# A change to a kernel

A Trainium2 kernel in raw Bass. Each change is traced through the code before it is run; then its result is given, and at the end why.

## The inputs

From the reference program:

~~~python
kernel_name = 'mk_gnn_resnorm_d4_gnn_r8_18ac4e'
~~~

The reference program's inputs, by name, type and shape:

~~~text
x: float32 [6250, 96]
src: int32 [206250]
dst: int32 [206250]
edge_attr_32: float32 [206250, 32]
L0_gnn_qW: float32 [96, 96]
L0_gnn_kW: float32 [96, 96]
L0_gnn_vW: float32 [96, 96]
L1_gnn_We: float32 [32, 96]
L1_gnn_be: float32 [96]
L1_gnn_W1: float32 [96, 96]
L1_gnn_b1: float32 [96]
L1_gnn_W2: float32 [96, 96]
L1_gnn_b2: float32 [96]
L1_gnn_gamma: float32 [96]
L1_gnn_beta: float32 [96]
L2_gnn_W1_msg: float32 [96, 96]
L2_gnn_W1_edge: float32 [32, 96]
L2_gnn_W1_root: float32 [96, 96]
L2_gnn_b1: float32 [96]
L2_gnn_W2_msg: float32 [96, 96]
L2_gnn_W2_edge: float32 [32, 96]
L2_gnn_W2_root: float32 [96, 96]
L2_gnn_b2: float32 [96]
L3_gnn_W: float32 [96, 96]
L3_gnn_att_src: float32 [96]
L3_gnn_att_dst: float32 [96]
L3_gnn_bias: float32 [96]
~~~

## The kernel

This version passes the check below. Parts that the changes do not touch are left out, as marked.

~~~python
from contextlib import ExitStack
import numpy as np
import concourse.bass as bass
from concourse import mybir
F32 = mybir.dt.float32
BF16 = mybir.dt.bfloat16
I32 = mybir.dt.int32
U16 = mybir.dt.uint16
ALU = mybir.AluOpType
ACT = mybir.ActivationFunctionType
AX_X = mybir.AxisListType.X
P = 128
K = 4
U = 4
CH = P * K
G = 7
HEADS = 4
# ... lines 18 to 30 left out
        self.sem, self.names = sem, list(names)
# ... lines 32 to 34 left out
    def wait(self, eng, name, it, back=0):
# ... lines 36 to 52 left out
def build(nc, t, n_nodes, n_edges, D, DE):
# ... lines 54 to 58 left out
    DH = D // HEADS
    PAY = D + HEADS
# ... lines 61 to 73 left out
    DN = D + 1
    NTL = NCH * K
    assert NTL <= 4 * 512
    assert TROW % P == 0 and D % HEADS == 0 and NT <= P and CH == 512
# ... lines 78 to 84 left out
    scan_out0 = scratch("scan_out0", (EP0, PAY))
# ... lines 86 to 95 left out
    def bcast_row(ap1d, parts, n):
        return ap1d.rearrange("(a n) -> a n", a=1).to_broadcast([parts, n])
    with ExitStack() as top:
# ... lines 99 to 145 left out
            def sem(self, n):
                if self.group and not n.startswith("g"):
                    key = f"{self.group}_{n}"
                    if key not in group_sems:
                        group_sems[key] = top.enter_context(nc.semaphore(key))
                    self.used.append(group_sems[key])
                    return group_sems[key]
                return self.ctx.enter_context(nc.semaphore(f"{self.name}_{n}"))
# ... lines 154 to 308 left out
        def dve_layernorm(e, V, it, y, d, sq, s1, s2, out, y_step, act, out_free=lambda: None):
# ... lines 310 to 314 left out
            V.give(e.tensor_tensor(d, y, s1[:, :].unsqueeze(2).to_broadcast([P, G, D]), ALU.subtract), "ln_cent")
# ... lines 316 to 323 left out
            V.give(e.tensor_tensor(out, d, s1[:, :].unsqueeze(2).to_broadcast([P, G, D]), ALU.mult), "ln_out")
# ... lines 325 to 333 left out
        with Phase("n1", group="node") as ph:
# ... lines 335 to 346 left out
            with nc.Block() as block:
# ... lines 348 to 369 left out
                def _(e):
                    def body(it):
                        T.wait(e, "tr", it)
                        A.give(e.activation(xT[:, :], TP[0:D, 0:G * P], ACT.Copy), "xT")
                        for i in range(3):
# ... lines 375 to 379 left out
                            e.activation(tab[i][:, 0:4, :], O[i][:, 0, :].rearrange("p (g c) -> p g c", c=P)[:, :, 0:D], ACT.Copy)
                            A.give(e.activation(tab[i][:, 4:G, :], O[i][:, 1, :].rearrange("p (g c) -> p g c", c=P)[:, 0:G - 4, 0:D], ACT.Copy), f"o{i}")
# ... lines 382 to 396 left out
        with Phase("sort", group="prep") as ph:
# ... lines 398 to 420 left out
            with nc.Block() as block:
# ... lines 422 to 458 left out
                def _(e):
                    for n, k in enumerate(LV):
                        for h in range(2):
                            e.wait_ge(s_fwd, 2 * n + h + 1)
                            _, hi = pairs(TP, h * HC, HC, 1 << n)
                            e.activation(upper[:, h, :].rearrange("p (b y) -> p b y", y=1 << n), hi, ACT.Copy, scale=-1.0).then_inc(s_up, 1)
                        e.wait_ge(s_back, 2 * n + 1)
                        if n < PB - 1:
                            e.activation(low[:, :], BP[:, 0:HC], ACT.Copy, scale=sign[:, n + 1:n + 2]).then_inc(s_low, 1)
                        else:
                            e.activation(low[:, :], BP[:, 0:HC], ACT.Copy).then_inc(s_low, 1)
                    turned = S2[1][:, :].rearrange("q (p c) -> q c p", c=CHI)
                    for h in range(2):
                        e.wait_ge(s_last, h + 1)
                        cs = slice(h * CHI // 2, (h + 1) * CHI // 2)
                        e.activation(turned[:, cs, :], TP[:, h * HC:(h + 1) * HC].rearrange("q (c p) -> q c p", p=P), ACT.Copy).then_inc(s_turn, 1)
                @block.vector
                def _(e):
# ... lines 477 to 563 left out
                    e.tensor_tensor(rel_b[:, :].rearrange("p (c e) -> p c e", e=P), by_tile, by_tile[:, :, 0:1].to_broadcast([P, CHI, P]),
# ... lines 565 to 584 left out
            junk2 = ph.sb("junk2", [P, CH])
            in_row = ph.sb("in_row", [P, NT])
            upto = ph.sb("upto", [P, NT])
            firsts_ps = ph.ps("firsts_ps", [P, 512])
            s_ld, s_first, s_pe, s_le, s_row, s_cnt, s_f = (ph.sem(n) for n in ("ld", "first", "pe", "le", "row", "cnt", "f"))
            s_g = row_got
            with nc.Block() as block:
                @block.sync
                def _(e):
                    with nc.allow_non_contiguous_dma(reason="one element of each row"):
                        e.dma_start(first_i[:, :], src_lin.rearrange("(a r c) -> a r c", a=1, c=CH)[:, :, 0:1]
                                    .rearrange("a r c -> a (r c)"), allow_slow_non_contiguous=True).then_inc(s_ld, 16)
                @block.tensor
                def _(e):
                    e.wait_ge(s_first, 1)
                    e.matmul(firsts_ps[:, 0:NCH0], ones_f[:, :], first_f[:, :], start=True, stop=True).then_inc(s_pe, 1)
                @block.gpsimd
                def _(e):
                    for q in range(NT):
                        e.wait_ge(s_row, q // G + 1)
                        if q >= G:
                            e.wait_ge(s_cnt, q - G + 1)
                        e.indirect_dma_start(got_i[:, q % G, :], None, src_rows,
                                             bass.IndirectOffsetOnAxis(row_i[:, q:q + 1], axis=0)).then_inc(s_g[q % G], 16)
                @block.vector
                def _(e):
                    e.wait_ge(s_ld, 16)
                    e.tensor_copy(first_f[:, :], first_i[:, :]).then_inc(s_first, 1)
                    e.wait_ge(s_pe, 1)
                    e.tensor_copy(firsts[:, :], firsts_ps[:, 0:NCH0]).then_inc(s_first, 1)
                    e.wait_ge(s_first, 2)
                    def rows_of(i):
                        for q in range(i * G, (i + 1) * G):
                            ins = e.tensor_scalar(junk[:, :], firsts[:, :], node_q[:, q:q + 1], 0.0, ALU.is_le, ALU.add, accum_out=rows_le[:, q:q + 1])
                            ins.then_inc(s_le, 1)
                            e.wait_ge(s_le, 2 * i + q + 1)
                        at = slice(i * G, (i + 1) * G)
                        e.tensor_scalar(row_f[:, at], rows_le[:, at], -1.0, 0.0, ALU.add, ALU.max).then_inc(s_le, 1)
                        e.wait_ge(s_le, 2 * i + (i + 1) * G + 1)
                        e.tensor_scalar(row_i[:, at], row_f[:, at], 1.0, None, ALU.mult).then_inc(s_row, 1)
                        e.nop().then_inc(s_le, 1)
                    def count(i):
                        for q in range(i * G, (i + 1) * G):
                            e.wait_ge(s_g[q % G], 16 * (NG + i + 1))
                            if q > 0:
                                e.wait_ge(s_cnt, q)
                            e.tensor_scalar(junk2[:, :], got_i[:, q % G, :], node_q[:, q:q + 1], 0.0, ALU.is_le, ALU.add,
                                            accum_out=in_row[:, q:q + 1]).then_inc(s_cnt, 1)
                    rows_of(0)
                    for i in range(1, NG):
                        rows_of(i)
                        count(i - 1)
                    count(NG - 1)
                    e.wait_ge(s_cnt, NT)
                    e.scalar_tensor_tensor(upto[:, :], row_f[:, :], float(CH), in_row[:, :], ALU.mult, ALU.add).then_inc(s_f, 1)
                    e.wait_ge(s_f, 1)
                    e.tensor_scalar(end0_idx[:, :], upto[:, :], -1.0, 0.0, ALU.add, ALU.max).then_inc(s_f, 1)
                    e.wait_ge(s_f, 2)
        with Phase("e0", group="edge") as ph:
            dst_c = dst0_cols
            pick = [ph.sb(f"pick{s}", [P, K, P]) for s in range(2)]
            rel = [ph.sb(f"rel{u}", [P, CH], BF16) for u in range(U)]
            keep = [ph.sb(f"keep{u}", [1, CH], BF16) for u in range(U)]
            window = [ph.sb(f"window{u}", [P, K, D]) for u in range(U)]
            got = [ph.sb(f"got{u}", [P, K, 2 * D]) for u in range(U)]
            prod = ph.sb("prod", [P, K, D])
            score = [ph.sb(f"score{s}", [P, K, HEADS]) for s in range(2)]
            pay = [ph.sb(f"pay{s}", [P, K, PAY]) for s in range(2)]
            msg = [ph.sb(f"msg{s}", [PAY, CH]) for s in range(2)]
            run = [ph.sb(f"run{s}", [PAY, CH]) for s in range(2)]
            out = [ph.sb(f"out{u}", [P, K, PAY]) for u in range(U)]
            Q = [ph.ps(f"Q{s}", [P, CH]) for s in range(2)]
            M = [ph.ps(f"M{s}", [P, CH]) for s in range(2)]
            Z = [ph.ps(f"Z{s}", [P, CH]) for s in range(2)]
            B = [ph.ps(f"B{s}", [P, CH]) for s in range(2)]
            s_init = ph.sem("init")
            s_rel = [ph.sem(f"rel{u}") for u in range(U)]
            s_keep = [ph.sem(f"keep{u}") for u in range(U)]
            s_w = [ph.sem(f"w{u}") for u in range(U)]
            s_g = [ph.sem(f"g{u}") for u in range(U)]
# ... lines 665 to 671 stand in the diff
            def after(e, sem, count):
                if count > 0:
                    e.wait_ge(sem, count)
            with nc.Block() as block:
                @block.sync
                def _(e):
                    def store(c):
                        e.wait_ge(a_out, c + 1)
                        e.dma_start(out_c[c], out[c % U][:, :, :].rearrange("p k d -> p (k d)")).then_inc(s_st[c % U], 16)
                    for c in range(NCH0):
                        u = c % U
                        after(e, t_q, c - U + 1)
                        for k in range(K):
                            row = e.value_load(first_row[0:1, c * K + k:c * K + k + 1], min_val=0, max_val=TROW - P)
                            e.dma_start(window[u][:, k, :], q_tab[bass.ds(row, P), :]).then_inc(s_w[u], 16)
                        if c >= U:
                            store(c - U)
                    for c in range(NCH0 - U, NCH0):
                        store(c)
                    for u in range(U):
                        e.wait_ge(s_st[u], 16 * (NCH0 // U))
                @block.gpsimd
                def _(e):
                    for c in range(NCH0):
                        u = c % U
                        after(e, v_pay, c - U + 1)
                        for k in range(K):
                            e.indirect_dma_start(got[u][:, k, :], None, kv_tab,
                                                 bass.IndirectOffsetOnAxis(dst_c[:, c * K + k:c * K + k + 1], axis=0)).then_inc(s_g[u], 16)
                @block.tensor
                def _(e):
                    def queries(c):
                        e.wait_ge(v_pick, c + 1)
                        e.wait_ge(s_w[c % U], 16 * K * (c // U + 1))
                        after(e, v_prod, c - 1)
                        for k in range(K):
                            ins = e.matmul(Q[c % 2][:, k * D:(k + 1) * D], pick[c % 2][:, k, :], window[c % U][:, k, :], start=True, stop=True)
                        ins.then_inc(t_q, 1)
                    def turn_back(c):
                        e.wait_ge(v_scan, c + 1)
                        after(e, a_out, c - 1)
                        for k in range(K):
                            ins = e.transpose(B[c % 2][:, k * PAY:(k + 1) * PAY], run[c % 2][:, k::K], ident[0:PAY, 0:PAY])
                        ins.then_inc(t_back, 1)
                    queries(0)
                    queries(1)
                    for c in range(NCH0):
                        e.wait_ge(s_keep[c % U], 16 * (c // U + 1))
# ... lines 720 to 725 stand in the diff
                        ins.then_inc(t_fwd, 1)
                        if c > 0:
                            turn_back(c - 1)
                        if c + 2 < NCH0:
                            queries(c + 2)
                    turn_back(NCH0 - 1)
                @block.vector
                def _(e):
                    def picks(c):
                        e.wait_ge(s_rel[c % U], 16 * (c // U + 1))
                        after(e, t_q, c - 1)
                        e.tensor_scalar(pick[c % 2][:, :, :].rearrange("p k e -> p (k e)"), rel[c % U][:, :], part_col[:, 0:1], None,
                                        ALU.is_equal).then_inc(v_pick, 1)
                    def scan(c):
                        e.wait_ge(a_msg, c + 1)
                        e.wait_ge(t_z, c + 1)
                        after(e, v_scan, c)
                        after(e, t_back, c - 1)
                        e.tensor_tensor_scan(run[c % 2][:, :], Z[c % 2][0:PAY, :], msg[c % 2][:, :], run[(c + 1) % 2][:, CH - 1:CH],
                                             ALU.mult, ALU.add).then_inc(v_scan, 1)
                    e.memset(run[1][:, :], 0.0).then_inc(s_init, 1)
                    e.wait_ge(s_init, 1)
                    picks(0)
                    picks(1)
                    for c in range(NCH0):
                        s = c % 2
                        e.wait_ge(s_g[c % U], 16 * K * (c // U + 1))
                        e.wait_ge(t_q, c + 1)
                        after(e, v_red, c)
# ... lines 755 to 761 stand in the diff
                                               top_score[:, c * K:(c + 1) * K].unsqueeze(2).to_broadcast([P, K, HEADS]),
                                               ALU.max, ALU.min).then_inc(v_clip, 1)
                        if c + 2 < NCH0:
                            picks(c + 2)
                        if c > 0:
                            scan(c - 1)
# ... lines 768 to 774 stand in the diff
                    def to_out(c):
                        e.wait_ge(t_back, c + 1)
                        if c >= U:
                            e.wait_ge(s_st[c % U], 16 * (c // U))
                        e.activation(out[c % U][:, :, :], B[c % 2][:, 0:K * PAY].rearrange("p (k d) -> p k d", k=K), ACT.Copy).then_inc(a_out, 1)
                    def rows_in(c):
                        after(e, v_pick, c - U + 1)
                        e.dma_start(rel[c % U][:, :], rel_c[c:c + 1].to_broadcast([P, CH])).then_inc(s_rel[c % U], 16)
                        after(e, t_z, c - U + 1)
                        e.dma_start(keep[c % U][:, :], keep_c[c:c + 1]).then_inc(s_keep[c % U], 16)
                    for c in range(U):
                        rows_in(c)
                    for c in range(NCH0):
# ... lines 788 to 794 stand in the diff
                        if c > 0:
                            to_out(c - 1)
                        if c + U < NCH0:
                            rows_in(c + U)
                    to_out(NCH0 - 1)
        with Phase("n2", group="node") as ph:
            agg = [ph.sb(f"agg{s}", [P, G, PAY]) for s in range(2)]
            den = ph.sb("den", [P, G, HEADS])
            y = ph.sb("y", [P, G, D])
            d = ph.sb("d", [P, G, D])
            sq = ph.sb("sq", [P, G, D])
            s1, s2 = ph.sb("s1", [P, G]), ph.sb("s2", [P, G])
            xo = ph.sb("xo", [P, G, D])
            V = ph.steps("V", ["den", "rden", "res", "x2", "y"] + LN + ["keep"])
            A = ph.steps("A", ["ln_std"])
            s_g, s_o = [ph.sem(f"g{s}") for s in range(2)], ph.sem("o")
            with nc.Block() as block:
                @block.gpsimd
                def _(e):
                    for it in range(NG):
                        V.wait(e, "res", it, 2)
                        for g in range(G):
                            e.indirect_dma_start(agg[it % 2][:, g, :], None, scan_out0,
                                                 bass.IndirectOffsetOnAxis(end0_idx[:, it * G + g:it * G + g + 1], axis=0)).then_inc(s_g[it % 2], 16)
                @block.vector
                def _(e):
                    def body(it):
                        acc = agg[it % 2]
                        e.wait_ge(s_g[it % 2], 16 * G * (it // 2 + 1))
                        V.give(e.tensor_scalar(den[:, :, :], acc[:, :, D:PAY], 1e-8, None, ALU.add), "den")
                        V.wait(e, "den", it)
                        V.give(e.reciprocal(den[:, :, :], den[:, :, :]), "rden")
                        V.wait(e, "rden", it)
                        V.give(e.tensor_tensor(y[:, :, :].rearrange("p g (h d) -> p g h d", h=HEADS),
                                               acc[:, :, 0:D].rearrange("p g (h d) -> p g h d", h=HEADS),
                                               den[:, :, :].unsqueeze(3).to_broadcast([P, G, HEADS, DH]), ALU.mult), "res")
                        V.wait(e, "res", it)
                        V.give(e.tensor_tensor(y[:, :, :], y[:, :, :], X[:, bass.ds(it * G, G), :], ALU.add), "x2")
                        V.wait(e, "x2", it)
                        V.give(e.tensor_tensor(y[:, :, :], y[:, :, :], X[:, bass.ds(it * G, G), :], ALU.add), "y")
                        wait_count(e, s_o, it, 16, 0)
                        dve_layernorm(e, V, it, y[:, :, :], d[:, :, :], sq[:, :, :], s1, s2, xo[:, :, :], "y", A)
                        V.give(e.tensor_scalar(X[:, bass.ds(it * G, G), :], xo[:, :, :], 1.0, None, ALU.mult), "keep")
                    loop(e, NG, body)
                @block.scalar
                def _(e):
                    def body(it):
                        act_std(e, A, V, it, s2)
                        V.wait(e, "ln_out", it)
                        e.dma_start(x_tab[bass.ds(it * (G * P), G * P), :].rearrange("(g p) d -> p g d", p=P), xo[:, :, :]).then_inc(s_o, 16)
                    loop(e, NG, body)
                    e.wait_ge(s_o, 16 * NG)
        def edge_pass(name, func, mask_row, op0, op1, edge_w):
            with Phase(name, group="edge") as ph:
                NI = NCH // U
                def turn_back_last(e, part):
                    part(NI, 0)
                idx = [ph.sb(f"idx{u}", [P, K], I32) for u in range(U)]
                got = [ph.sb(f"got{u}", [P, K, D]) for u in range(U)]
                attr = [ph.sb(f"attr{u}", [DE + 1, CH]) for u in range(U)]
                mask = [ph.sb(f"mask{u}", [1, CH], BF16) for u in range(U)]
                emsg = [ph.sb(f"emsg{s}", [P, K, D]) for s in range(2)]
                msg = [ph.sb(f"msg{s}", [D, CH]) for s in range(2)]
                run = [ph.sb(f"run{s}", [D, CH]) for s in range(2)]
                out = [ph.sb(f"out{u}", [P, K, D]) for u in range(U)]
                EA = [ph.ps(f"EA{s}", [P, CH]) for s in range(2)]
                M = [ph.ps(f"M{s}", [P, CH]) for s in range(2)]
                Z = [ph.ps(f"Z{s}", [P, CH]) for s in range(2)]
                B = [ph.ps(f"B{s}", [P, CH]) for s in range(2)]
                s_ix = ph.sem("ix")
                s_init = ph.sem("init")
                s_ld = [ph.sem(f"ld{u}") for u in range(U)]
                s_g = [ph.sem(f"g{u}") for u in range(U)]
                s_st = [ph.sem(f"st{u}") for u in range(U)]
                T = [ph.steps(f"T{u}", ["attr", "fwd", "back"]) for u in range(U)]
                A = [ph.steps(f"A{u}", ["msg", "out"]) for u in range(U)]
                V = [ph.steps(f"V{u}", ["add", "scan"]) for u in range(U)]
                mask_c = mask_row.rearrange("(c e) -> c e", e=CH)
                out_c = scan_out.rearrange("(c p k) d -> c p (k d)", p=P, k=K)
                with nc.Block() as block:
# ... lines 875 to 903 left out
                    def _(e):
# ... lines 905 to 918 left out
                        def step(it, u):
# ... lines 920 to 929 left out
                            A[v].wait(e, "msg", it, back)
# ... lines 931 to 939 left out
                    def _(e):
# ... lines 941 to 944 left out
                        def scan(it, u):
# ... lines 946 to 948 left out
                            A[v].wait(e, "msg", it, back)
# ... lines 950 to 953 left out
                            V[v].give(e.tensor_tensor_scan(run[p][:, :], Z[p][0:D, :], msg[p][:, :], run[q][:, CH - 1:CH], op0, op1), "scan")
# ... lines 955 to 968 left out
                    def _(e):
                        def to_out(it, u):
# ... lines 971 to 973 left out
                            A[v].give(e.activation(out[v][:, :, :], B[v % 2][:, 0:K * D].rearrange("p (k d) -> p k d", k=K), ACT.Copy), "out")
                        def step(it, u):
# ... lines 976 to 978 left out
                            A[u].give(e.activation(msg[u % 2][:, :], M[u % 2][0:D, :], func), "msg")
# ... lines 980 to 997 left out
        class Projection:
# ... lines 999 to 1021 left out
            def scalar(self, e, it):
                self.T.wait(e, "tr", it)
                self.A.give(e.activation(self.xT[:, :], self.TP[0:D, 0:G * P], ACT.Copy), "xT")
                self.T.wait(e, "mm0", it)
                wait_count(e, self.stored, it, 16, 0)
                self.A.give(e.activation(self.tab[:, :, :], self.O[0][:, 0:G * P].rearrange("p (g c) -> p g c", c=P)[:, :, 0:D], ACT.Copy), "tab")
# ... lines 1028 to 1030 left out
            def vector(self, e, it, back):
                self.T.wait(e, "mm1", it, back)
                self.V.give(e.tensor_tensor(R[:, bass.ds((it - back) * G, G), :], self.O[1][:, 0:G * P].rearrange("p (g c) -> p g c", c=P)[:, :, 0:D],
                                            self.bias_row[:, :].unsqueeze(1).to_broadcast([P, G, D]), ALU.add), "root")
        with Phase("n3", group="node") as ph:
# ... lines 1036 to 1050 left out
            with nc.Block() as block:
# ... lines 1052 to 1055 left out
                def _(e):
                    def body(it):
# ... lines 1058 to 1060 left out
                        V.give(e.tensor_tensor(h[:, :, :], agg[:, :, :], flag[:, bass.ds(it * G, G)].unsqueeze(2).to_broadcast([P, G, D]), ALU.mult), "flag")
# ... lines 1062 to 1081 left out
                def _(e):
                    def body(it):
                        T.wait(e, "tr", it)
                        A.give(e.activation(hT[:, :], TP[0:D, 0:G * P], ACT.Copy), "hT")
# ... lines 1086 to 1127 left out
                S = p2.steps("S", ["source"])
# ... lines 1129 to 1172 left out
        edge_pass("e2a", ACT.Copy, neg_row, ALU.add, ALU.max, we["W1_edge"])
        def dve_conv(e, V, it, agg, both, conv):
            at = bass.ds(it * G, G)
            V.give(e.tensor_tensor(both[:, :, :], agg[:, :, :], flag[:, at].unsqueeze(2).to_broadcast([P, G, D]), ALU.mult), "flag")
# ... lines 1177 to 1213 left out
        edge_pass("e2b", ACT.Copy, neg_row, ALU.add, ALU.max, we["W2_edge"])
        with Phase("n6", group="node") as ph:
# ... lines 1216 to 1232 left out
            with nc.Block() as block:
                @block.vector
                def _(e):
                    def scores(it, back):
# ... lines 1237 to 1240 left out
                        H.give(e.tensor_tensor(pr_src[:, :, :], tab[:, :, 0:D], rows["att_src"][:, :].unsqueeze(1).to_broadcast([P, G, D]), ALU.mult), "times_src")
                        H.give(e.tensor_tensor(pr_dst[:, :, :], tab[:, :, 0:D], rows["att_dst"][:, :].unsqueeze(1).to_broadcast([P, G, D]), ALU.mult), "times_dst")
# ... lines 1243 to 1277 left out
                def _(e):
                    def body(it):
                        act_std(e, A, V, it, s2)
                        T.wait(e, "tr", it)
                        AH.give(e.activation(xT[:, :], TP[0:D, 0:G * P], ACT.Copy), "xT")
# ... lines 1283 to 1286 left out
                        AH.give(e.activation(tab[:, :, 0:D], h, ACT.Copy), "h")
                        AH.give(e.activation(R[:, bass.ds(it * G, G), :], h, ACT.Copy), "keep_h")
# ... lines 1289 to 1359 left out
        with Phase("e3", group="edge") as ph:
# ... lines 1361 to 1379 left out
            msg = [ph.sb(f"msg{s}", [DN, CH]) for s in range(2)]
# ... lines 1381 to 1392 left out
            A = [ph.steps(f"A{u}", ["msg", "out"]) for u in range(U)]
            V = [ph.steps(f"V{u}", ["add", "scan"]) for u in range(U)]
            H = ph.steps("H", [f"hold{u}" for u in range(U)] + ["exp"])
# ... lines 1396 to 1407 left out
            with nc.Block() as block:
# ... lines 1409 to 1443 left out
                def _(e):
# ... lines 1445 to 1452 left out
                    def step(it, u):
# ... lines 1454 to 1461 left out
                        A[v].wait(e, "msg", it, back)
# ... lines 1463 to 1467 left out
                    def batch(it):
# ... lines 1469 to 1477 left out
                        H.wait(e, "exp", it)
# ... lines 1479 to 1491 left out
                def _(e):
# ... lines 1493 to 1499 left out
                    for at in (0, 32, 64):
                        e.tensor_copy(sel[at:at + BT, :, :], ident[at:at + BT, at:at + BT].unsqueeze(2).to_broadcast([BT, BT, DN])).then_inc(s_init, 1)
                    e.wait_ge(s_init, 7)
                    def scan(it, u):
# ... lines 1504 to 1506 left out
                        A[v].wait(e, "msg", it, back)
# ... lines 1508 to 1511 left out
                        V[v].give(e.tensor_tensor_scan(run[p][:, :], Z[p][0:DN, :], msg[p][:, :], run[q][:, CH - 1:CH], ALU.mult, ALU.add), "scan")
                    def step(it, u):
# ... lines 1514 to 1517 left out
                        V[u].give(e.tensor_tensor(emsg[u % 2][:, :, :], hold[:, u * K:(u + 1) * K, 0:DN],
                                                  WT[:, u * K:(u + 1) * K].unsqueeze(2).to_broadcast([P, K, DN]), ALU.mult), "add")
# ... lines 1520 to 1524 left out
                    def batch(it):
# ... lines 1526 to 1542 left out
                        VB.give(e.tensor_tensor(z[:, :], rm[:, 0:P], neg_t[:, :], ALU.add), "before")
# ... lines 1544 to 1546 left out
                        H.wait(e, "exp", it)
# ... lines 1548 to 1563 left out
                def _(e):
                    def to_out(it, u):
# ... lines 1566 to 1568 left out
                        A[v].give(e.activation(out[v][:, :, :], B[v % 2][:, 0:K * DN].rearrange("p (k d) -> p k d", k=K), ACT.Copy), "out")
                    def step(it, u):
# ... lines 1571 to 1573 left out
                        A[u].give(e.activation(msg[u % 2][:, :], M[u % 2][0:DN, :], ACT.Copy), "msg")
                        if summed(it, u, 1):
                            to_out(it, u)
                    def body(it):
                        for u in range(U):
# ... lines 1579 to 1582 left out
                            H.give(e.activation(hold[:, u * K:(u + 1) * K, :], got[u][:, :, :], ACT.Copy), f"hold{u}")
                        VB.wait(e, "d", it)
                        H.give(e.activation(wd[:, :, :], wd[:, :, :], ACT.Exp), "exp")
# ... lines 1586 to 1589 left out
        with Phase("n7", group="node") as ph:
# ... lines 1591 to 1605 left out
            bc = lambda ap, n: ap.unsqueeze(2).to_broadcast([P, G, n])
            with nc.Block() as block:
# ... lines 1608 to 1611 left out
                def _(e):
                    def body(it):
# ... lines 1614 to 1636 left out
                        op(e.tensor_tensor(y[:, :, :], d[:, :, :], rows["bias"][:, :].unsqueeze(1).to_broadcast([P, G, D]), ALU.add), "y")
# ... lines 1638 to 1646 left out
                def _(e):
                    def body(it):
                        V.wait(e, "own_exponent", it)
                        A.give(e.activation(em[:, :], m2[:, :], ACT.Exp), "em")
                        A.give(e.activation(es[:, :], z2[:, :], ACT.Exp), "es")
# ... lines 1652 to 1665 left out
    n_nodes, D = x.shape
# ... lines 1667 to 1699 left out
~~~

## The check

Each version is built for the chip and then run in the instruction-level simulator with its race detector on. The run must end, and the outputs must be finite and agree with the reference within bounds. A version can fail by a data race, a semaphore race, a deadlock, NaN or inf, wrong values, a read of memory that it has not written, or a refusal by the build. The simulator fills memory that was never written with NaN and refuses most reads of bytes that still belong to an earlier tile.

## Change 1, to the kernel above

~~~diff
--- before.py
+++ after.py
@@ -665,7 +665,9 @@
             s_st = [ph.sem(f"st{u}") for u in range(U)]
             v_pick, v_prod, v_red, v_clip, v_pay, v_scan = (ph.sem("v_" + n) for n in ("pick", "prod", "red", "clip", "pay", "scan"))
             t_q, t_z, t_fwd, t_back = (ph.sem("t_" + n) for n in ("q", "z", "fwd", "back"))
-            a_exp, a_msg, a_out = (ph.sem("a_" + n) for n in ("exp", "msg", "out"))
+            a_exp, a_den, a_msg, a_out = (ph.sem("a_" + n) for n in ("exp", "den", "msg", "out"))
+            def weight(s):
+                return Q[s][:, K * D:K * PAY].rearrange("p (k h) -> p k h", k=K)
             rel_c = rel_row.rearrange("(c e) -> c e", e=CH)
             keep_c = keep0_row.rearrange("(c e) -> c e", e=CH)
             out_c = scan_out0.rearrange("(c p k) d -> c p (k d)", p=P, k=K)
@@ -720,6 +722,7 @@
                         after(e, v_scan, c - 1)
                         e.matmul(Z[c % 2][0:PAY, :], ones_b[:, 0:PAY], keep[c % U][:, :], start=True, stop=True).then_inc(t_z, 1)
                         e.wait_ge(v_pay, c + 1)
+                        e.wait_ge(a_den, c + 1)
                         after(e, a_msg, c - 1)
                         for k in range(K):
                             ins = e.transpose(M[c % 2][0:PAY, k * P:(k + 1) * P], pay[c % 2][:, k, :], ident[:, :])
@@ -755,7 +758,7 @@
                         e.tensor_tensor(prod[:, :, :], Q[s][:, 0:K * D].rearrange("p (k d) -> p k d", k=K), got[c % U][:, :, 0:D],
                                         ALU.mult).then_inc(v_prod, 1)
                         e.wait_ge(v_prod, c + 1)
-                        after(e, a_exp, c - 1)
+                        after(e, a_den, c - 1)
                         e.tensor_reduce(score[s][:, :, :], prod[:, :, :].rearrange("p k (h d) -> p k h d", h=HEADS), AX_X, ALU.add).then_inc(v_red, 1)
                         e.wait_ge(v_red, c + 1)
                         e.scalar_tensor_tensor(score[s][:, :, :], score[s][:, :, :], -10.0,
@@ -768,7 +771,7 @@
                         e.wait_ge(a_exp, c + 1)
                         e.tensor_tensor(pay[s][:, :, 0:D].rearrange("p k (h d) -> p k h d", h=HEADS),
                                         got[c % U][:, :, D:2 * D].rearrange("p k (h d) -> p k h d", h=HEADS),
-                                        pay[s][:, :, D:PAY].unsqueeze(3).to_broadcast([P, K, HEADS, DH]), ALU.mult).then_inc(v_pay, 1)
+                                        weight(s).unsqueeze(3).to_broadcast([P, K, HEADS, DH]), ALU.mult).then_inc(v_pay, 1)
                     scan(NCH0 - 1)
                 @block.scalar
                 def _(e):
@@ -788,7 +791,9 @@
                         s = c % 2
                         e.wait_ge(v_clip, c + 1)
                         after(e, t_fwd, c - 1)
-                        e.activation(pay[s][:, :, D:PAY], score[s][:, :, :], ACT.Exp).then_inc(a_exp, 1)
+                        after(e, v_pay, c - 1)
+                        e.activation(weight(s), score[s][:, :, :], ACT.Exp).then_inc(a_exp, 1)
+                        e.activation(pay[s][:, :, D:PAY], score[s][:, :, :], ACT.Exp).then_inc(a_den, 1)
                         e.wait_ge(t_fwd, c + 1)
                         after(e, v_scan, c - 1)
                         e.activation(msg[s][:, :], M[s][0:PAY, :], ACT.Copy).then_inc(a_msg, 1)
~~~

### Trace

1. The diff, hunk by hunk.
 - Hunk 1 adds semaphore `a_den` and `weight(s)`, the columns `K * D:K * PAY` of PSUM tile `Q[s]`, viewed as [P, K, HEADS].
 - Hunk 2 adds `e.wait_ge(a_den, c + 1)` on TensorE before the transposes of `pay`.
 - Hunk 3 changes the wait before the `tensor_reduce` into `score[s]` from `a_exp` to `a_den`.
 - Hunk 4 makes the payload product read `weight(s)` in PSUM instead of `pay[s][:, :, D:PAY]`.
 - Hunk 5 adds `after(e, v_pay, c - 1)`, an Exp into `weight(s)` that increments `a_exp`, and a second Exp into `pay[s][:, :, D:PAY]` that increments `a_den`.

2. Shape and legality of `weight(s)`. `Q` is [P, 512], and its fp32 columns fill one 2 KiB bank. The slice is 4 * HEADS = 16 columns, from 4D to 4D + 16. The same extent, `K * PAY`, is used on `B[c % 2][:, 0:K * PAY]`, whose tile also has 512 columns. `M[...][0:PAY, ...]` needs PAY <= 128, so 4 * PAY <= 512 and the slice ends inside the bank. The view has k step 4 and h step 1. ScalarE may write 4-byte elements to PSUM. The product on VectorE has one PSUM input (`weight`) and one SBUF input (`got`). The Trainium skill's PSUM page allows at most one PSUM tensor input, so this is legal. The broadcast shape [P, K, HEADS, DH] is what it was. No SBUF or PSUM space is added.

3. Are the weight bytes written before they are read? At c = 0: `queries(0)` raises `t_q` to 1; VectorE runs prod, reduce and clip, and `v_clip` becomes 1. ScalarE waits `v_clip` >= 1, writes all 16 columns of `weight(0)`, and increments `a_exp` on that instruction. VectorE waits `e.wait_ge(a_exp, c + 1)`, here 1, and reads. The increment sits on the PSUM write itself, so the bytes have landed. At c = 1 the same holds in `Q[1]`.

4. Can TensorE write the bank of `Q[s]` while ScalarE writes, or VectorE reads, the weights? `queries(c)` alone waits only on `v_pick`, `s_w` and `after(e, v_prod, c - 1)`, and `v_prod` rises before the weights exist. By that wait `queries(2)` could start after prod(0), in the bank where `weight(0)` is still to be written. The PSUM page states that a different address in the same bank and quadrant still collides.
 The issue place decides. In trip c TensorE first runs `e.wait_ge(v_pay, c + 1)`, then the transposes, then `turn_back(c - 1)`, and only then `queries(c + 2)`. At c = 0, `queries(2)` follows a wait for `v_pay` >= 1, raised by the completed read of `weight(0)`; that read followed `a_exp` >= 1. At c = 5, `queries(7)` uses `Q[1]` after `v_pay` >= 6. The leading `queries(0)` and `queries(1)` use different banks, and `weight(1)` waits through `v_clip` >= 2 for `t_q` >= 2. On the last trips no query is issued. Closed by the `v_pay` wait already on TensorE's queue.

5. Do ScalarE and VectorE meet in one Q bank? ScalarE writes `weight(c)` after `v_clip` >= c + 1, so the prod of c has finished reading `Q[s]`. While it writes, VectorE runs `picks(c + 2)` and `scan(c - 1)`, which touch `pick`, `Z`, `msg` and `run`, then stops at the `a_exp` wait. While VectorE reads `weight(c)`, ScalarE is in the second Exp (SBUF only) and then waits `t_fwd` >= c + 1, which follows `v_pay` >= c + 1. For c + 1 the bank is the other one. The next write to this bank, `weight(c + 2)`, has `after(e, v_pay, c + 1)`. No overlap remains.

6. Does `start=True` in the queries damage the weights? The zero region covers the whole bank, but only bits are cleared, and no matmul accumulates in `Q`. Each weight is rewritten after `queries(c)` and read before `queries(c + 2)`. ScalarE writes do not depend on the bits.

7. Does the second Exp race with the payload product? After `a_exp` both write `pay[s]` at once: ScalarE columns D to D + 3 of each k, VectorE columns 0 to D - 1. The bytes are disjoint, and VectorE no longer reads D:PAY. The reader is the transpose, which now waits for both `v_pay` >= c + 1 and `a_den` >= c + 1. Without the latter the denominator columns could be stale; the added line covers it.

8. Reuse of `pay[s]`. The Exp into D:PAY at c = 2 follows `after(e, t_fwd, c - 1)`, that is `t_fwd` >= 1, so the transposes of c = 0 are done. VectorE's write of 0:D at c = 2 follows `a_exp` >= 3, raised after the same ScalarE wait, so it inherits the order.

9. Reuse of `score[s]`. Both Exps of c - 2 read it. The reduce of c waits `a_den` >= c - 1, which covers the second Exp; the first was covered when the product of c - 2 waited for `a_exp` >= c - 1. At c = 0 and 1 the helper skips the wait because the count is not positive, and nothing has yet been read.

10. Is there a cycle? At c = 2 ScalarE needs `v_clip` >= 3, `t_fwd` >= 1 and `v_pay` >= 1. `v_pay` >= 1 comes from VectorE's trip 0, before clip(2). The reduce of c = 2 needs `a_den` >= 1, from ScalarE's trip 0, right after its first Exp. TensorE's trip 0 needs `a_den` >= 1, which depends on nothing from that trip's transposes. ScalarE waits `t_fwd` >= c + 1 only after both Exps are issued. On the last trip NCH0 - 1, `a_den` reaches NCH0, the value TensorE waits for. No cycle.

11. Semaphore bookkeeping. `a_den` has one incrementing engine, and each wait names a monotone value. It goes through `ph.sem`, as `edge_a_den`, and is recorded in `used`; the lines that clear used semaphores are left out, as is the semaphore total. The name `weight` could shadow an outer name only in omitted lines.

12. Values. Both Exps take the same `score[s]`, so numerator and denominator weights agree, and clipping is unchanged. The riskiest new access is the ScalarE write into a bank that TensorE refills; `e.wait_ge(v_pay, c + 1)` ahead of `queries(c + 2)` closes it. No fault was found in the printed lines, so the forecast is a pass, with a small remainder for the semaphore total and names in lines left out.

Verdict before the run: it passes the check (chance of passing: 88 in 100).

### Result

The version passed the check. It also gave the right result on a Trainium2 chip.

## Why change 1 passed

A near version failed with a data race:

~~~text
PsumBankConflict: PSUM bank conflict (core 0): Activation READ(e0_Q0) and the earlier DVE READ(e0_Q0) both use PSUM bank 0, partitions 0-31, and nothing orders them: the earlier instruction is DVE instruction #947 and engine Activation is only synchronized with DVE instructions through #945.
Prior Instruction I-42437 : DVE TensorTensor wait:S[edge_a_exp]>=1 out=[dt.float32@e0_pay0_set:[[400, 128], [100, 4], [1, 96]]] in=[dt.float32@e0_got0_set+96:[[768, 128], [192, 4], [1, 96]], dt.float32@e0_Q0_set+384:[[512, 128], [1, 16], [0, 24]]] op=AluOpType.mult  update:S[edge_v_pay]++1
[cut]
~~~

From that version to this one:

~~~diff
--- before.py
+++ after.py
@@ -759,5 +759,5 @@
                                         ALU.mult).then_inc(v_prod, 1)
                         e.wait_ge(v_prod, c + 1)
-                        after(e, a_exp, c - 1)
+                        after(e, a_den, c - 1)
                         e.tensor_reduce(score[s][:, :, :], prod[:, :, :].rearrange("p k (h d) -> p k h d", h=HEADS), AX_X, ALU.add).then_inc(v_red, 1)
                         e.wait_ge(v_red, c + 1)
@@ -794,6 +794,5 @@
                         after(e, v_pay, c - 1)
                         e.activation(weight(s), score[s][:, :, :], ACT.Exp).then_inc(a_exp, 1)
-                        e.wait_ge(a_exp, c + 1)
-                        e.activation(pay[s][:, :, D:PAY], weight(s), ACT.Copy).then_inc(a_den, 1)
+                        e.activation(pay[s][:, :, D:PAY], score[s][:, :, :], ACT.Exp).then_inc(a_den, 1)
                         e.wait_ge(t_fwd, c + 1)
                         after(e, v_scan, c - 1)
~~~

The closest risk is PSUM tile `Q[s]`, now used by three engines. TensorE refills it; `e.wait_ge(v_pay, c + 1)` stands ahead of `queries(c + 2)` on TensorE's queue, so the refill follows the payload product's read. Between ScalarE and VectorE, `e.wait_ge(a_exp, c + 1)` puts the product after the Exp into `weight(s)`, and `after(e, v_pay, c - 1)` puts the next Exp into that bank after the product.

The near version shows the remaining gap. Its second activation copied `weight(s)` out of PSUM. Once `a_exp` rose, that copy and the product both read bank 0. The message names the product: DVE TensorTensor #947, waiting `S[edge_a_exp]>=1`, against an Activation READ of `e0_Q0`. The second id is cut, but the Copy is the only printed ScalarE read of `Q` in this phase. Its `e.wait_ge(a_exp, c + 1)` waited on ScalarE's own Exp, and `v_pay` came too late to order it.

Here the second activation reads `score[s]`, in SBUF, so nothing of ScalarE is in that bank during the product. Since `score[s]` gains a later reader, the reduce waits `a_den`.

The deciding rule is the PSUM page's: two engines in one bank and quadrant collide, reads against reads included. The message reports the same rule.

The trace in hindsight. The forecast was right. Step 5 decided it: "While VectorE reads `weight(c)`, ScalarE is in the second Exp (SBUF only)" is exactly what the near version lacked. Step 4 correctly found the TensorE refill closed, and step 9 correctly gave the reason for the `a_den` wait on `score[s]`. The message gives D = 96 and PAY = 100, so `weight(s)` is columns 384 to 399, inside 512, as step 2 argued without the numbers. Step 11 rested on left-out lines for semaphore clearing and the semaphore total; the pass settles both for this kernel.

To carry over. When an intermediate moves from SBUF into a PSUM bank, list every engine that touches that bank, readers included, and check that each pair on different engines is ordered; a shared wait on the producer does not order two readers.
